# A change to a kernel

A Trainium2 kernel in Tile for eight cores. Each change is traced through the code before it is run; then its result is given, and at the end why.

## The inputs

From the reference program:

~~~python
kernel_name = 'mk_conv_seq_d2_conv_nhwc192_b73fcd'
~~~

The reference program's inputs, by name, type and shape, before any split over the cores:

~~~text
x: bfloat16 [16, 56, 56, 192]
L0_conv_ln1_w: bfloat16 [192]
L0_conv_ln1_b: bfloat16 [192]
L0_conv_qkv_w: bfloat16 [192, 576]
L0_conv_qkv_b: bfloat16 [576]
L0_conv_proj_w: bfloat16 [192, 192]
L0_conv_proj_b: bfloat16 [192]
L0_conv_ln2_w: bfloat16 [192]
L0_conv_ln2_b: bfloat16 [192]
L0_conv_mlp_w1: bfloat16 [192, 768]
L0_conv_mlp_b1: bfloat16 [768]
L0_conv_mlp_w2: bfloat16 [768, 192]
L0_conv_mlp_b2: bfloat16 [192]
L1_conv_x_proj_weight: bfloat16 [4, 44, 192]
L1_conv_dt_projs_weight: bfloat16 [4, 192, 12]
L1_conv_dt_projs_bias: bfloat16 [4, 192]
L1_conv_A_logs: bfloat16 [768, 16]
L1_conv_Ds: bfloat16 [768]
L1_conv_ln_weight: bfloat16 [192]
L1_conv_ln_bias: bfloat16 [192]
~~~

## The kernel

This version passes the check below.

~~~python
import math
from contextlib import ExitStack
import concourse.bass as bass
from concourse import mybir
from concourse.masks import make_identity
F32 = mybir.dt.float32
I32 = mybir.dt.int32
I16 = mybir.dt.int16
BF = mybir.dt.bfloat16
AF = mybir.ActivationFunctionType
OP = mybir.AluOpType
AX = mybir.AxisListType
ET = mybir.EngineType
C = 192
L = 3136
CH = 784
NS = 16
G = 2
LO, HI = slice(0, 64), slice(64, 128)
ALL = slice(0, 128)
def input_shard_spec():
    return {"x": (("core_a", "core_b", "hbm"), None, None, None)}
def kernel(tc, ins, outs):
    Kern(tc, tc.nc, ins, outs[0]).build()
class Kern:
    def __init__(self, tc, nc, ins, out):
        self.tc, self.nc, self.ins, self.out = tc, nc, ins, out
        self.upfront = True
        self.rot = 0
        self.rows_done = 0
    def mm(self, out, lhsT, rhs, start=True, stop=True, **kw):
        self.nc.tensor.matmul(out, lhsT=lhsT, rhs=rhs, start=start, stop=stop, **kw)
    def bank(self, dt=F32):
        return self.psm.tile([128, 512 if dt == F32 else 1024], dt, tag="m", name="pm")
    def acopy(self, out, in_, scale=1.0, bias=None):
        if bias is None:
            self.nc.scalar.activation(out, in_, AF.Copy, scale=scale)
        else:
            self.nc.scalar.activation(out, in_, AF.Identity, scale=scale, bias=bias)
    def ecopy(self, out, in_, bias=None):
        if not self.upfront:
            self.acopy(out, in_, bias=bias)
        elif bias is None:
            self.nc.vector.tensor_copy(out, in_)
        else:
            self.nc.vector.tensor_scalar(out, in_, bias, None, OP.add)
    def build(self):
        tc, nc = self.tc, self.nc
        with ExitStack() as es:
            ec = es.enter_context
            self.cst = ec(tc.tile_pool(name="cst", bufs=1))
            self.dram = ec(tc.tile_pool(name="dram", bufs=1, space=bass.MemoryType.DRAM))
            ec(tc.manual_schedule(engines={ET.PE, ET.Activation, ET.DVE, ET.Pool}))
            self.sp = ec(tc.tile_pool(name="prep", bufs=1))
            self.idf = self.cst.tile([128, 128], F32, name="idf")
            make_identity(nc, self.idf[:])
            psum = tc.tile_pool(name="psum", bufs=8, space=bass.MemoryType.PSUM)
            self.psm = psum.__enter__()
            self.open_l0(4)
            self.setup_first()
            self.plan()
            g0 = self.preps[0]
            rows = [(img, wi) for img in range(2) for wi in (7, 0, 1, 2, 3, 4, 5, 6)]
            gens, self.rest = [self.l0(*r) for r in rows[:-4]], rows[-4:]
            self.interleave(gens, 4, [self.setup_layer0(), self.setup_scan(), self.wait_for_rows(g0)], apart=6)
            for _ in g0:
                pass
            self.ready = 1
            self.close_l0()
            psum.__exit__(None, None, None)
            self.upfront = False
            self.psm = ec(tc.tile_pool(name="psm", bufs=2, space=bass.MemoryType.PSUM))
            self.psb = ec(tc.tile_pool(name="psb", bufs=1, space=bass.MemoryType.PSUM))
            self.ss = ec(tc.tile_pool(name="scan", bufs=1, reuse_waits="tile"))
            for i in range(2):
                self.yN.append(self.ss.tile([128, L], BF, name="yN0") if i == 0 else self.xT[0])
                self.yX.append(self.ss.tile([128, L], BF, name="yX0") if i == 0 else self.xU[0])
            self.yU.append(self.ss.tile([128, L], BF, name="yU0"))
            self.scan_phase(ec)
    def interleave(self, gens, width, extra=(), apart=0):
        gens, extra = list(gens), list(extra)
        live, since = [], apart
        while gens or live or extra:
            if extra and next(extra[0], "end") == "end":
                extra.pop(0)
            since += 1
            while gens and len(live) < width and since >= apart:
                live.append(gens.pop(0))
                since = 0
            live = [g for g in live if next(g, "end") != "end"]
    def wait_for_rows(self, gen):
        while self.rows_done < 3:
            yield
        yield from gen
    def setup_first(self):
        nc, ins, cst = self.nc, self.ins, self.cst
        self.loads = {}
        for wi in (7, 0, 1, 2, 3)[:4]:
            self.load(0, wi)
        w = self.w = lambda n: ins[n][:]
        names = ["ln1w", "ln1b", "ln2w", "ln2b", "projb", "b2"]
        full = ["L0_conv_ln1_w", "L0_conv_ln1_b", "L0_conv_ln2_w", "L0_conv_ln2_b", "L0_conv_proj_b", "L0_conv_mlp_b2"]
        vr = self.lp.tile([18, 192], BF, name="vr")
        for i, n in enumerate(full):
            nc.scalar.dma_start(out=vr[i:i + 1, :], in_=w(n).unsqueeze(0))
        nc.scalar.dma_start(out=vr[6:9, :], in_=w("L0_conv_qkv_b").rearrange("(a c) -> a c", a=3))
        nc.scalar.dma_start(out=vr[9:13, :], in_=w("L1_conv_Ds").rearrange("(a c) -> a c", a=4))
        nc.scalar.dma_start(out=vr[13:17, :], in_=w("L1_conv_dt_projs_bias"))
        nc.scalar.dma_start(out=vr[17:18, :], in_=w("L1_conv_ln_weight").unsqueeze(0))
        names += ["qb", "kb", "vb"] + ["D%d" % k for k in range(4)] + ["dtb%d" % k for k in range(4)] + ["lnw"]
        self.vr = vr
        b1r = self.lp.tile([6, 128], BF, name="b1r")
        nc.scalar.dma_start(out=b1r[:], in_=w("L0_conv_mlp_b1").rearrange("(a c) -> a c", a=6))
        self.b1r = b1r
        vb = cst.tile([128, 2, 18], BF, name="vb")
        vf = cst.tile([128, 2, 18], F32, name="vf")
        b1f = cst.tile([128, 6], F32, name="b1f")
        self.vbt, self.vft, self.b1f = vb, vf, b1f
        col = lambda n: (0 if n[-1] == "L" else 1, names.index(n[:-1]))
        self.vb = lambda n, sl=ALL: vb[sl, col(n)[0], col(n)[1]:col(n)[1] + 1]
        self.vf = lambda n, sl=ALL: vf[sl, col(n)[0], col(n)[1]:col(n)[1] + 1]
        q = w("L0_conv_qkv_w")
        self.qkvl = cst.tile([128, 576], BF, name="qkvl")
        self.qkvu = cst.tile([128, 576], BF, name="qkvu")
        nc.vector.memset(self.qkvu[HI, :], 0.0)
        for t, r, e in ((self.qkvl, slice(0, 128), nc.sync), (self.qkvu[LO, :], slice(128, 192), nc.scalar)):
            e.dma_start(out=t[:, 0:192], in_=q[r, 0:192])
            e.dma_start(out=t[:, 192:256], in_=q[r, 320:384])
            e.dma_start(out=t[:, 256:384], in_=q[r, 192:320])
            e.dma_start(out=t[:, 384:576], in_=q[r, 384:576])
        p = w("L0_conv_proj_w")
        self.prl = cst.tile([128, 256], BF, name="prl")
        self.pru = cst.tile([128, 256], BF, name="pru")
        nc.vector.memset(self.pru[HI, :], 0.0)
        for t, r in ((self.prl, slice(0, 128)), (self.pru[LO, :], slice(128, 192))):
            nc.sync.dma_start(out=t[:, 0:192], in_=p[r, :])
            nc.sync.dma_start(out=t[:, 192:256], in_=p[r, 128:192])
        w1 = w("L0_conv_mlp_w1")
        self.w1l = cst.tile([128, 768], BF, name="w1l")
        self.w1u = cst.tile([128, 768], BF, name="w1u")
        nc.vector.memset(self.w1u[HI, :], 0.0)
        nc.sync.dma_start(out=self.w1l[:], in_=w1[0:128, :])
        nc.scalar.dma_start(out=self.w1u[LO, :], in_=w1[128:192, :])
        w2 = w("L0_conv_mlp_w2").rearrange("(a p) c -> p a c", p=128)
        self.w2 = cst.tile([128, 6, 256], BF, name="w2")
        nc.sync.dma_start(out=self.w2[:, :, 0:192], in_=w2)
        nc.scalar.dma_start(out=self.w2[:, :, 192:256], in_=w2[:, :, 128:192])
        self.xw = self.lp.tile([44, 4, 192], BF, name="xw")
        nc.sync.dma_start(out=self.xw[:], in_=w("L1_conv_x_proj_weight").rearrange("k c d -> c k d"))
        self.dwl = self.lp.tile([128, 4, 12], BF, name="dwl")
        self.dwu = self.lp.tile([64, 4, 12], BF, name="dwu")
        dw = w("L1_conv_dt_projs_weight")
        nc.sync.dma_start(out=self.dwl[:], in_=dw[:, 0:128, :].rearrange("k d r -> d k r"))
        nc.sync.dma_start(out=self.dwu[:], in_=dw[:, 128:192, :].rearrange("k d r -> d k r"))
        self.alg = self.lp.tile([128, 6, 16], BF, name="alg")
        al = w("L1_conv_A_logs").rearrange("(k d) n -> d k n", k=4)
        nc.sync.dma_start(out=self.alg[:, 0:4], in_=al[0:128])
        for j in range(2):
            for e, sl in enumerate((LO, HI)):
                nc.sync.dma_start(out=self.alg[sl, 4 + j], in_=al[128:192, 2 * j + e])
        self.lnbrow = cst.tile([128, 192], BF, name="lnbrow")
        nc.gpsimd.memset(self.lnbrow[:], 0.0)
        nc.sync.dma_start(out=self.lnbrow[0:1, :], in_=w("L1_conv_ln_bias").unsqueeze(0))
        idf = self.idf
        ident = self.ident = cst.tile([128, 128], BF, name="ident")
        nc.vector.tensor_copy(ident[:], idf[:])
        self.mhalf = cst.tile([98, 4], F32, name="mhalf")
        nc.vector.memset(self.mhalf[:], -0.5)
        self.id56 = cst.tile([128, 56], BF, name="id56")
        nc.vector.tensor_copy(self.id56[LO, :], ident[LO, 0:56])
        nc.vector.tensor_copy(self.id56[HI, :], ident[HI, 64:120])
        self.ones = cst.tile([128, 128], BF, name="ones")
        nc.vector.memset(self.ones[:], 1.0)
        cl = self.cl = cst.tile([128, 256], BF, name="cl")
        cu = cst.tile([128, 256], BF, name="cu")
        nc.vector.memset(cl[:], -1.0)
        nc.vector.memset(cu[:], -1.0)
        nc.vector.tensor_scalar(cl[:, 0:128], idf[:], 192.0, -1.0, OP.mult, OP.add)
        for c0 in (128, 192):
            nc.vector.tensor_scalar(cu[LO, c0:c0 + 64], idf[LO, 0:64], 192.0, -1.0, OP.mult, OP.add)
            nc.vector.tensor_scalar(cu[HI, c0:c0 + 64], idf[HI, 64:128], 192.0, -1.0, OP.mult, OP.add)
        self.cun = cst.tile([128, 256], BF, name="cun")
        self.cux = cst.tile([128, 256], BF, name="cux")
        for t, sl, z in ((self.cun, LO, HI), (self.cux, HI, LO)):
            nc.vector.tensor_copy(t[sl, :], cu[sl, :])
            nc.vector.memset(t[z, :], 0.0)
        self.onesu = cst.tile([128, 1], BF, name="onesu")
        nc.vector.memset(self.onesu[LO, :], 1.0)
        nc.vector.memset(self.onesu[HI, :], 0.0)
        self.row1 = cst.tile([128, 98], BF, name="row1")
        nc.vector.memset(self.row1[:], 0.0)
        nc.vector.memset(self.row1[0:1, :], 1.0)
        self.bias = cst.tile([128, 12], F32, name="bias")
        self.xT = [cst.tile([128, L], BF, name="xT%d" % i) for i in range(2)]
        self.xU = [cst.tile([128, L], BF, name="xU%d" % i) for i in range(2)]
        self.yN, self.yX, self.yU = [], [], []
        self.u = [self.sp.tile([128, 7, 2, 64], BF, name="u%d" % i) for i in range(3)]
        self.upar = 0
        self.dc = [self.sp.tile([128, 7, 2, 64], BF, name="dc%d" % i) for i in range(2)]
        self.uT = [self.sp.tile([128, 7, 2, 128], BF, name="uT%d" % i) for i in range(4)]
        self.utpar = 0
        self.uTbusy = [False] * 4
        self.A = cst.tile([128, 6, 16], F32, name="A")
        self.dtb = cst.tile([128, 6], F32, name="dtb")
        self.wdcl = cst.tile([128, 4, 128], BF, name="wdcl")
        self.wdcu = cst.tile([128, 4, 128], BF, name="wdcu")
        self.wdt = cst.tile([128, 4, 256], BF, name="wdt")
        self.diagD = cst.tile([128, 2, 128], BF, name="diagD")
        self.diagW = cst.tile([128, 2, 128], BF, name="diagW")
        self.carry = [cst.tile([128, NS], F32, name="carry%d" % t) for t in range(3)]
    def setup_layer0(self):
        nc = self.nc
        ident, qkvl, qkvu, bias = self.ident, self.qkvl, self.qkvu, self.bias
        p = self.bank(BF)
        nc.tensor.transpose(p[:, 0:18], self.vr[:, 0:128], ident[0:18, 0:18])
        nc.tensor.transpose(p[LO, 18:36], self.vr[:, 128:192], ident[0:18, 0:18])
        nc.tensor.transpose(p[HI, 18:36], self.vr[:, 128:192], ident[0:18, 0:18])
        nc.tensor.transpose(p[:, 36:42], self.b1r[:, :], ident[0:6, 0:6])
        nc.vector.tensor_copy(self.vbt[:].rearrange("p a b -> p (a b)"), p[:, 0:36])
        nc.vector.tensor_copy(self.vft[:].rearrange("p a b -> p (a b)"), p[:, 0:36])
        nc.vector.tensor_copy(self.b1f[:], p[:, 36:42])
        yield
        scale = (C // 6) ** -0.5
        pt = self.bank()
        j = [0]
        def fold(wl, wu, c0, m, vl, vu):
            o = pt[0:m, j[0]:j[0] + 1]
            j[0] += 1
            self.mm(o, wl[:, c0:c0 + m], vl, True, False)
            self.mm(o, wu[:, c0:c0 + m], vu, False, True)
            return o
        bl, bu = self.vb("ln1bL"), self.vb("ln1bU")
        bbf = self.cst.tile([128, 2], BF, name="bbf")
        nc.vector.memset(bbf[HI, 1:2], 0.0)
        o = [fold(qkvl, qkvu, c0, m, bl, bu) for c0, m in ((0, 128), (128, 128), (256, 128), (384, 128), (512, 64))]
        nc.vector.tensor_scalar(bias[:, 0:1], o[0], self.vf("qbL"), scale, OP.add, OP.mult)
        nc.vector.tensor_scalar(bias[LO, 1:2], o[1][LO], self.vf("qbU", LO), scale, OP.add, OP.mult)
        nc.vector.tensor_scalar(bias[HI, 1:2], o[1][HI], self.vf("kbU", HI), None, OP.add)
        nc.vector.tensor_scalar(bias[:, 2:3], o[2], self.vf("kbL"), None, OP.add)
        nc.vector.tensor_scalar(bbf[:, 0:1], o[3], self.vf("vbL"), None, OP.add)
        nc.vector.tensor_scalar(bbf[LO, 1:2], o[4], self.vf("vbU", LO), None, OP.add)
        for d, n, sl in ((qkvl, "ln1wL", ALL), (qkvu, "ln1wU", ALL)):
            nc.vector.tensor_scalar(d[:, 0:192], d[:, 0:192], self.vf(n, sl), scale, OP.mult, OP.mult)
            nc.vector.tensor_scalar(d[:, 192:576], d[:, 192:576], self.vf(n, sl), None, OP.mult)
        yield
        o = [fold(self.prl, self.pru, c0, 128, bbf[:, 0:1], bbf[:, 1:2]) for c0 in (0, 128)]
        nc.vector.tensor_scalar(bias[:, 4:5], o[0], self.vf("projbL"), None, OP.add)
        nc.vector.tensor_scalar(bias[:, 5:6], o[1], self.vf("projbU"), None, OP.add)
        bl, bu = self.vb("ln2bL"), self.vb("ln2bU")
        j0 = j[0]
        for i in range(6):
            fold(self.w1l, self.w1u, i * 128, 128, bl, bu)
        nc.vector.tensor_tensor(bias[:, 6:12], pt[:, j0:j0 + 6], self.b1f[:], OP.add)
        nc.vector.tensor_scalar(self.w1l[:], self.w1l[:], self.vf("ln2wL"), None, OP.mult)
        nc.vector.tensor_scalar(self.w1u[:], self.w1u[:], self.vf("ln2wU"), None, OP.mult)
        yield
    def setup_scan(self):
        nc, ident, idf = self.nc, self.ident, self.idf
        for t in (self.wdcl, self.wdcu, self.wdt, *self.u, *self.dc, *self.uT):
            nc.gpsimd.memset(t[:], 0.0)
        for k in range(4):
            p = self.bank(BF)
            nc.tensor.transpose(p[:, 0:44], self.xw[:, k, 0:128], ident[0:44, 0:44])
            nc.tensor.transpose(p[LO, 64:108], self.xw[:, k, 128:192], ident[0:44, 0:44])
            nc.tensor.transpose(p[HI, 64:108], self.xw[:, k, 128:192], ident[0:44, 0:44])
            nc.tensor.transpose(p[0:12, 128:256], self.dwl[:, k, :], ident[:, :])
            nc.tensor.transpose(p[0:12, 256:320], self.dwu[:, k, :], ident[LO, LO])
            yield
            us = LO if k % 2 == 0 else HI
            for o, ps, wdc in ((0, ALL, self.wdcl), (64, us, self.wdcu)):
                nc.vector.tensor_copy(wdc[ps, k, 0:12], p[ps, o:o + 12])
                nc.vector.tensor_copy(wdc[ps, k, 32:48], p[ps, o + 28:o + 44])
                nc.vector.tensor_copy(wdc[ps, k, 64:80], p[ps, o + 12:o + 28])
            nc.vector.tensor_copy(self.wdt[0:12, k, 0:128], p[0:12, 128:256])
            o = 128 if k % 2 == 0 else 192
            nc.vector.tensor_copy(self.wdt[0:12, k, o:o + 64], p[0:12, 256:320])
            yield
        nc.scalar.activation(self.A[:], self.alg[:], AF.Exp)
        nc.vector.tensor_scalar(self.A[:], self.A[:], -1.0, None, OP.mult)
        nc.vector.tensor_copy(self.dtb[:, 0:4], self.vft[:, 0, 13:17])
        for j in range(2):
            nc.vector.tensor_copy(self.dtb[LO, 4 + j:5 + j], self.vf("dtb%dU" % (2 * j), LO))
            nc.vector.tensor_copy(self.dtb[HI, 4 + j:5 + j], self.vf("dtb%dU" % (2 * j + 1), HI))
        dsum = self.cst.tile([128, 2], F32, name="dsum")
        nc.vector.tensor_reduce(dsum[:], self.vft[:, :, 9:13], axis=AX.X, op=OP.add)
        nc.vector.memset(self.diagD[:, 1], 0.0)
        nc.vector.tensor_scalar(self.diagD[:, 0], idf[:], dsum[:, 0:1], None, OP.mult)
        nc.vector.tensor_scalar(self.diagD[LO, 1], idf[LO, :], dsum[LO, 1:2], None, OP.mult)
        nc.vector.memset(self.diagW[:, 1], 0.0)
        nc.vector.tensor_scalar(self.diagW[:, 0], idf[:], self.vf("lnwL"), None, OP.mult)
        nc.vector.tensor_scalar(self.diagW[LO, 1], idf[LO, :], self.vf("lnwU", LO), None, OP.mult)
        yield
    def open_l0(self, n):
        self._l0 = self.tc.tile_pool(name="l0_%d" % n, bufs=1, **({} if n > 1 else {"reuse_waits": "tile"}))
        self.lp = lp = self._l0.__enter__()
        self.lb = n
        self.l0par = 0
        self.qwl = [lp.tile([128, 8, 64], BF, name="qwl%d" % i) for i in range(n)]
        self.qku = [lp.tile([128, 8, 64], BF, name="qku%d" % i) for i in range(n)]
        self.kel = [lp.tile([128, 4, 8, 49], BF, name="kel%d" % i) for i in range(n)]
        self.keu = [lp.tile([128, 2, 8, 49], BF, name="keu%d" % i) for i in range(n)]
        self.oeu = [lp.tile([128, 7, 59], BF, name="oeu%d" % i) for i in range(n)]
        for i in range(n):
            for t in (self.qwl[i], self.qku[i], self.kel[i], self.keu[i], self.oeu[i]):
                self.nc.gpsimd.memset(t[:], 0.0)
    def close_l0(self):
        self._l0.__exit__(None, None, None)
    def load(self, img, wi):
        nc = self.nc
        x = self.ins["x"]
        h0 = (7 * wi + 3) % 56
        xt = self.lp.tile([98, 4, 256], BF, tag="xt", name="xt", bufs=2 if self.lb == 1 else self.lb)
        for d, f in ((slice(0, 192), slice(0, 192)), (slice(192, 256), slice(128, 192))):
            if wi < 7:
                src = x[img, h0:h0 + 7].rearrange("h w c -> (h w) c").rearrange("(q p) c -> p q c", p=98)
                nc.sync.dma_start(out=xt[:, :, d], in_=src[:, :, f])
            else:
                sa = x[img, 52:56].rearrange("h w c -> (h w) c")[:, f]
                sb = x[img, 0:3].rearrange("h w c -> (h w) c")[:, f]
                nc.sync.dma_start(out=xt[:, 0:2, d], in_=sa[0:196].rearrange("(q p) c -> p q c", p=98))
                nc.sync.dma_start(out=xt[0:28, 2, d], in_=sa[196:224])
                nc.sync.dma_start(out=xt[28:98, 2, d], in_=sb[0:70])
                nc.sync.dma_start(out=xt[:, 3, d], in_=sb[70:168])
        self.loads[(img, wi)] = xt
    def rstd(self, var, scale, eps, n4=4):
        nc, lp = self.nc, self.lp
        v = lp.tile([98, 4], F32, tag="lv", name="lv", bufs=self.lb)
        rt = lp.tile([98, 4], F32, tag="lr", name="lr", bufs=self.lb)
        nc.scalar.activation(v[:], var, AF.Copy, scale=scale, bias=eps)
        yield
        nc.gpsimd.tensor_tensor(rt[:], v[:], self.mhalf[:], OP.pow)
        yield
        return rt
    def ln(self, terms, outl, outu, rdt=BF):
        nc, lp = self.nc, self.lp
        xcl = lp.tile([128, 392], BF, tag="xnl", name="xcl", bufs=self.lb)
        xcu = lp.tile([128, 392], BF, tag="xnu", name="xcu", bufs=self.lb)
        sl = lp.tile([128, 392], BF, tag="sql", name="sql", bufs=self.lb)
        su = lp.tile([128, 392], BF, tag="squ", name="squ", bufs=self.lb)
        for xc, s, cs in ((xcl, sl, slice(0, 128)), (xcu, su, slice(128, 256))):
            p = self.bank()
            for i, (kind, ap) in enumerate(terms):
                wt = {"l": self.cl, "n": self.cun, "x": self.cux}[kind]
                self.mm(p[:, 0:392], wt[:, cs], ap, i == 0, i == len(terms) - 1)
            yield
            self.acopy(xc[:], p[:, 0:392], scale=1.0 / 192.0)
            nc.scalar.activation(s[:], p[:, 0:392], AF.Square, scale=1.0 / 192.0)
        yield
        p = self.bank()
        for q in range(4):
            qs = slice(98 * q, 98 * q + 98)
            self.mm(p[0:98, q:q + 1], sl[:, qs], self.ones[:, 0:1], True, False)
            self.mm(p[0:98, q:q + 1], su[:, qs], self.onesu[:, :], False, True)
        yield
        rt = yield from self.rstd(p[0:98, 0:4], 1.0 / 192.0, 1e-5)
        p = self.bank()
        for q in range(4):
            self.mm(p[:, 98 * q:98 * q + 98], rt[:, q:q + 1].broadcast_to([98, 128]), self.idf[0:98, 0:98])
        yield
        r = lp.tile([128, 392], rdt, tag="rr", name="rr", bufs=self.lb)
        self.acopy(r[:], p[:, 0:392])
        yield
        e = nc.gpsimd if rdt == BF else nc.vector
        e.tensor_mul(outl, xcl[:], r[:])
        e.tensor_mul(outu, xcu[:], r[:])
        yield
    def l0(self, img, wi, nxt=None):
        nc, lp = self.nc, self.lp
        B1, B2 = self.lb, 2 * self.lb
        h0 = (7 * wi + 3) % 56
        if (img, wi) not in self.loads:
            self.load(img, wi)
            yield
        xt = self.loads.pop((img, wi))
        st = lp.tile([98, 4, 6], F32, tag="st", name="st", bufs=B1)
        mv = lp.tile([98, 4, 2], F32, tag="mv", name="mv", bufs=B1)
        for q in range(4):
            nc.vector.bn_stats(st[:, q], xt[:, q, 0:192])
        for q in range(4):
            nc.vector.bn_aggr(mv[:, q], st[:, q])
        p = self.bank(BF)
        for q in range(4):
            nc.tensor.transpose(p[:, q * 98:(q + 1) * 98], xt[:, q, 0:128], self.ident[0:98, 0:98])
        for q in range(4):
            nc.tensor.transpose(p[:, 392 + q * 98:392 + (q + 1) * 98], xt[:, q, 128:256], self.ident[0:98, 0:98])
        yield
        xl = lp.tile([128, 392], BF, tag="xl", name="xl", bufs=B1)
        xu = lp.tile([128, 392], BF, tag="xu", name="xu", bufs=B1)
        self.ecopy(xl[:], p[:, 0:392])
        self.ecopy(xu[:], p[:, 392:784])
        rt = yield from self.rstd(mv[:, :, 1], 1.0, 1e-5)
        xn = xt
        for q in range(4):
            nc.vector.tensor_scalar(xn[:, q], xt[:, q], mv[:, q, 0:1], rt[:, q:q + 1], OP.subtract, OP.mult)
        yield
        p = self.bank(BF)
        for q in range(4):
            nc.tensor.transpose(p[:, q * 98:(q + 1) * 98], xn[:, q, 0:128], self.ident[0:98, 0:98])
        for q in range(4):
            nc.tensor.transpose(p[:, 392 + q * 98:392 + (q + 1) * 98], xn[:, q, 128:256], self.ident[0:98, 0:98])
        yield
        xnl = lp.tile([128, 8, 49], BF, tag="xnl", name="xnl", bufs=B1)
        xnu = lp.tile([128, 8, 49], BF, tag="xnu", name="xnu", bufs=B1)
        for dst, o in ((xnl, 0), (xnu, 392)):
            a3 = p[:, o:o + 392].rearrange("p (r w) -> p r w", w=56)
            d4 = dst[:].rearrange("p j (r c) -> p r j c", c=7)
            self.ecopy(d4[:, :, 0:7], a3[:, :, 3:52].rearrange("p r (j c) -> p r j c", c=7))
            self.ecopy(d4[:, :, 7, 0:4], a3[:, :, 52:56])
            self.ecopy(d4[:, :, 7, 4:7], a3[:, :, 0:3])
        yield
        if nxt is not None:
            self.load(*nxt)
        par = self.l0par % self.lb
        self.l0par += 1
        qwl, qku, kel, keu, oeu = self.qwl[par], self.qku[par], self.kel[par], self.keu[par], self.oeu[par]
        fl = xnl[:].rearrange("p j q -> p (j q)")
        fu = xnu[:].rearrange("p j q -> p (j q)")
        kl = lp.tile([128, 8, 49], BF, tag="sql", name="kl", bufs=B1)
        def proj(c0):
            p = self.bank()
            self.mm(p[:, 0:392], self.qkvl[:, c0:c0 + 128], fl, True, False)
            self.mm(p[:, 0:392], self.qkvu[:, c0:c0 + 128], fu, False, True)
            return p[:, 0:392].rearrange("p (j q) -> p j q", q=49)
        a = proj(128)
        yield
        self.acopy(qku[:, :, 0:49], a, bias=self.bias[:, 1:2])
        a = proj(256)
        yield
        for h in range(2):
            nc.sync.dma_start(out=keu[32 * h:32 * h + 32, h], in_=qku[64 + 32 * h:96 + 32 * h, :, 0:49])
        self.acopy(kl[:], a, bias=self.bias[:, 2:3])
        a = proj(0)
        yield
        for h in range(4):
            nc.sync.dma_start(out=kel[32 * h:32 * h + 32, h], in_=kl[32 * h:32 * h + 32])
        self.acopy(qwl[:, :, 0:49], a, bias=self.bias[:, 0:1])
        oel = lp.tile([128, 7, 59], BF, tag="oel", name="oel", bufs=B1)
        H = lp.tile([128, 2892], BF, tag="H", name="H", bufs=B1)
        vs = [H[0:49, 384 * i:384 * i + 384] for i in range(2)]
        prs = [H[:, 768 + 294 * i:768 + 294 * i + 294].rearrange("p (h k) -> p h k", h=6) for i in range(2)]
        pTs = [H[0:49, 1356 + 768 * i:1356 + 768 * i + 768] for i in range(2)]
        def mm_v(j):
            p = self.bank()
            for e in range(2):
                o = p[0:49, e * 192:(e + 1) * 192]
                self.mm(o, xnl[:, j + e, :], self.qkvl[:, 384:576], True, False)
                self.mm(o, xnu[:, j + e, :], self.qkvu[:, 384:576], False, True)
            return p
        def ev_v(p, i):
            self.acopy(vs[i], p[0:49, 0:384])
            return vs[i].rearrange("p (e c) -> p e c", e=2)
        def mm_s(j):
            p = self.bank()
            for e in range(2):
                sl = slice(64 * e, 64 * e + 64)
                self.mm(p[sl, 0:196], qwl[:, j + e, :], kel[:, :, j + e, :])
                self.mm(p[sl, 196:294], qku[:, j + e, :], keu[:, :, j + e, :])
            return p
        def ev_max(p):
            nm = lp.tile([128, 6], F32, tag="nm", name="nm", bufs=B2)
            nc.vector.tensor_reduce(nm[:], p[:, 0:294].rearrange("p (h k) -> p h k", h=6), axis=AX.X, op=OP.max, negate=True)
            return nm
        def ev_exp(p, nm, i):
            s3 = p[:, 0:294].rearrange("p (h k) -> p h k", h=6)
            pr = prs[i]
            for h in range(6):
                nc.scalar.activation(pr[:, h], s3[:, h], AF.Exp, bias=nm[:, h:h + 1])
            return pr
        def norm(pr):
            es = lp.tile([128, 6], F32, tag="es", name="es", bufs=B2)
            nc.vector.tensor_reduce(es[:], pr, axis=AX.X, op=OP.add)
            nc.vector.reciprocal(es[:], es[:])
            nc.gpsimd.tensor_mul(pr, pr, es[:].unsqueeze(2).broadcast_to([128, 6, 49]))
        def mm_t(pr):
            p = self.bank(BF)
            for h in range(6):
                nc.tensor.transpose(p[0:49, h * 128:(h + 1) * 128], pr[:, h], self.ident[:, :])
            return p
        def ev_t(p, i):
            self.ecopy(pTs[i], p[0:49, 0:768])
            return pTs[i].rearrange("p (h q) -> p h q", h=6)
        def mm_o(p, i, v, pT):
            for h in range(6):
                sl = slice(32 * (h % 4), 32 * (h % 4) + 32)
                for e in range(2):
                    c0 = 256 * (h // 4) + 128 * i + 64 * e
                    self.mm(p[sl, c0:c0 + 49], v[:, e, 32 * h:32 * h + 32], pT[:, h, 64 * e:64 * e + 49])
        for j in (0, 4):
            p = mm_v(j)
            yield
            va = ev_v(p, 0)
            p = mm_s(j)
            yield
            nm = ev_max(p)
            yield
            pa = ev_exp(p, nm, 0)
            p = mm_v(j + 2)
            yield
            vb_ = ev_v(p, 1)
            norm(pa)
            p = mm_s(j + 2)
            yield
            nm = ev_max(p)
            yield
            pb = ev_exp(p, nm, 1)
            p = mm_t(pa)
            yield
            ta = ev_t(p, 0)
            norm(pb)
            yield
            p = mm_t(pb)
            yield
            tb = ev_t(p, 1)
            yield
            p = self.bank()
            mm_o(p, 0, va, ta)
            mm_o(p, 1, vb_, tb)
            yield
            c0 = 7 * j + 3
            for dst, sl, o in ((oel, ALL, 0), (oeu, LO, 256)):
                src = p[sl, o:o + 256].rearrange("p (a q) -> p a q", a=4)[:, :, 0:49].rearrange("p a (r c) -> p a r c", c=7)
                self.ecopy(dst[sl, :, c0:c0 + 28].rearrange("p r (a c) -> p a r c", c=7), src)
        yield
        nc.gpsimd.tensor_copy(oel[:, :, 0:3], oel[:, :, 56:59])
        nc.gpsimd.tensor_copy(oeu[:, :, 0:3], oeu[:, :, 56:59])
        yield
        x1l = lp.tile([128, 392], BF, tag="x1l", name="x1l", bufs=B1)
        x1u = lp.tile([128, 392], BF, tag="x1u", name="x1u", bufs=B1)
        for x1, x0, c0, b in ((x1l, xl, 0, 4), (x1u, xu, 128, 5)):
            p = self.bank()
            self.mm(p[:, 0:392], self.ident[:, :], x0[:], True, False)
            self.mm(p[:, 0:392], self.prl[:, c0:c0 + 128], oel[:, :, 0:56], False, False)
            self.mm(p[:, 0:392], self.pru[:, c0:c0 + 128], oeu[:, :, 0:56], False, True)
            yield
            self.ecopy(x1[:], p[:, 0:392], bias=self.bias[:, b:b + 1])
        yield
        x2l = lp.tile([128, 392], BF, tag="sql", name="x2l", bufs=B1)
        x2u = lp.tile([128, 392], BF, tag="squ", name="x2u", bufs=B1)
        yield from self.ln([("l", x1l[:]), ("n", x1u[:])], x2l[:], x2u[:])
        hf = H[:, 0:2352]
        h1 = hf.rearrange("p (a b) -> p a b", a=6)
        for i in range(6):
            p = self.bank()
            self.mm(p[:, 0:392], self.w1l[:, i * 128:(i + 1) * 128], x2l[:], True, False)
            self.mm(p[:, 0:392], self.w1u[:, i * 128:(i + 1) * 128], x2u[:], False, True)
            if i % 2 == 1:
                yield
            self.acopy(h1[:, i], p[:, 0:392], bias=self.bias[:, 6 + i:7 + i])
        yield
        nc.scalar.activation(hf, hf, AF.Gelu)
        yield "heavy"
        pieces = [(0, 7, h0)] if wi < 7 else [(0, 4, 52), (4, 7, 0)]
        for c0, x1 in ((0, x1l), (128, x1u)):
            p = self.bank()
            self.mm(p[:, 0:392], self.ident[:, :], x1[:], True, False)
            for i in range(6):
                self.mm(p[:, 0:392], self.w2[:, i, c0:c0 + 128], h1[:, i], False, i == 5)
            yield
            for a, b, d in pieces:
                s = p[:, 56 * a:56 * b]
                if c0 == 0:
                    self.ecopy(self.xT[img][:, 56 * d:56 * (d + b - a)], s, bias=self.vf("b2L"))
                else:
                    self.ecopy(self.xU[img][LO, 56 * d:56 * (d + b - a)], s[LO], bias=self.vf("b2U", LO))
                    self.ecopy(self.xU[img][HI, 0:L].rearrange("p (w h) -> p h w", h=56)[:, d:d + b - a],
                               s[HI].rearrange("p (r w) -> p r w", w=56), bias=self.vf("b2U", HI))
        self.rows_done += 1
        yield
    def tview(self, buf, k, c, r0, nr):
        if k % 2 == 0:
            o = (14 * c + r0) * 56
            return buf[:, o:o + nr * 56].rearrange("p (r w) -> p r w", w=56)
        v = buf[:, 0:L].rearrange("p (h w) -> p w h", w=56)
        return v[:, 14 * c + r0:14 * c + r0 + nr, :]
    def plan(self):
        self.groups, self.blocks, self.preps = [], [], []
        def add(img, c, tiles):
            gi = len(self.groups)
            self.groups.append((img, c, tiles))
            self.preps.append(self.prep(gi))
            for t in tiles:
                self.blocks.append((gi, t))
        add(0, 0, [("T", 0)])
        add(0, 0, [("U", 0, 1), ("T", 1)])
        for c in range(1, 4):
            add(0, c, [("T", 0), ("U", 0, 1), ("T", 1)])
        for c in (3, 2, 1, 0):
            add(0, c, [("T", 3), ("U", 2, 3), ("T", 2)])
        for c in range(4):
            add(1, c, [("T", 0), ("U", 0, 1), ("T", 1)])
        for c in (3, 2):
            add(1, c, [("T", 3), ("U", 2, 3), ("T", 2)])
        for c in (1, 0):
            add(1, c, [("T", 3), ("U", 2, 3)])
        for c in (1, 0):
            add(1, c, [("T", 2)])
        self.res = [dict() for _ in self.groups]
    def prep(self, gi):
        nc, sp = self.nc, self.sp
        img, c, tiles = self.groups[gi]
        res = self.res[gi]
        XT, XU = self.xT[img], self.xU[img]
        ks = []
        for t in tiles:
            for k in t[1:]:
                if k not in ks:
                    ks.append(k)
        for k in ks:
            dc = self.dc[k % 2]
            for hf in range(2):
                p = self.bank()
                o = p[:, 0:392]
                self.mm(o, self.wdcl[:, k], self.tview(XT, k, c, 7 * hf, 7), True, False)
                o0 = c * CH + 392 * hf
                us = LO if gi == 0 else ALL
                self.mm(o, self.wdcu[us, k], XU[us, o0:o0 + 392], False, True)
                yield
                self.acopy(dc[:, :, hf, 0:56], o.rearrange("p (s w) -> p s w", w=56))
            cd = self.dram.tile([NS, CH], BF, tag="cd%d" % (k % 2), name="cd", bufs=3)
            for hf in range(2):
                nc.sync.dma_start(out=cd[:, 392 * hf:392 * hf + 392].rearrange("n (s w) -> n s w", w=56), in_=dc[32:48, :, hf, 0:56])
            yield
            bt = sp.tile([128, 7, NS], F32, tag="bt%d" % (k % 2), name="bt", bufs=3)
            p = self.bank()
            for s in range(7):
                self.mm(p[:, s * NS:(s + 1) * NS], dc[:, s].rearrange("p e w -> p (e w)"), self.ident[:, 64:80])
            yield
            self.acopy(bt[:].rearrange("p s n -> p (s n)"), p[:, 0:7 * NS])
            res[k] = (dc, cd, bt)
        dts = []
        for t in tiles:
            dt = sp.tile([128, CH], F32, tag="dt", name="dt", bufs=5)
            dts.append(dt)
            ti = t[1] if t[0] == "T" else 4 + t[1] // 2
            for hf in range(2):
                p = self.bank()
                sl = slice(392 * hf, 392 * hf + 392)
                if t[0] == "T":
                    self.mm(p[:, 0:392], self.wdt[:, t[1], 0:128], res[t[1]][0][:, :, hf, 0:56])
                else:
                    for e, k in enumerate(t[1:]):
                        self.mm(p[:, 0:392], self.wdt[:, k, 128:256], res[k][0][:, :, hf, 0:56], e == 0, e == 1)
                yield
                self.acopy(dt[:, sl], p[:, 0:392], bias=self.dtb[:, ti:ti + 1])
        for dt in dts:
            nc.scalar.activation(dt[:], dt[:], AF.Softplus)
        yield "heavy"
        us_ = []
        for t, dt in zip(tiles, dts):
            u = self.u[self.upar % 3]
            self.upar += 1
            us_.append(u)
            o = u[:].rearrange("p s e w -> p e s w")[:, :, :, 0:56]
            xv = self.tview(XT, t[1], c, 0, 14) if t[0] == "T" else self.tview(XU, 0, c, 0, 14)
            nc.gpsimd.tensor_tensor(o, dt[:].rearrange("p (e s w) -> p e s w", e=2, s=7),
                                    xv.rearrange("p (e s) w -> p e s w", e=2), OP.mult)
            yield
        yield
        yield
        for t, dt, u in zip(tiles, dts, us_):
            slot = self.utpar % 4
            self.utpar += 1
            while self.uTbusy[slot]:
                yield "wait"
            self.uTbusy[slot] = True
            p = self.bank(BF)
            for s in range(7):
                nc.tensor.transpose(p[:, s * 128:(s + 1) * 128], u[:, s].rearrange("p e w -> p (e w)"), self.ident[:, :])
            yield
            uT = self.uT[slot]
            for e, ps in enumerate((LO, HI)):
                self.acopy(uT[ps, :, e, :], p[ps, 0:896].rearrange("p (s d) -> p s d", s=7))
            res[t] = (dt, uT, slot)
        yield
    def make_diag(self, bt, n, idx):
        nc = self.nc
        d = self.ss.tile([128, 7, 56], BF, tag="dg", name="dg", bufs=26)
        if idx % 4 != 3:
            nc.gpsimd.tensor_tensor(d[:], self.id56[:].unsqueeze(1).broadcast_to([128, 7, 56]),
                                    bt[:, :, n:n + 1].broadcast_to([128, 7, 56]), OP.mult)
        else:
            for s in range(7):
                nc.scalar.activation(d[:, s], self.id56[:], AF.Copy, scale=bt[:, s, n:n + 1])
        return d
    def scan_phase(self, ec):
        nc, sp, tc = self.nc, self.ss, self.tc
        blocks, groups = self.blocks, self.groups
        nb = len(blocks)
        its = [(bi, n) for bi in range(nb) for n in range(NS)]
        T = len(its)
        atile, btile, htile, gtile, ytile, cbc, dgt = {}, {}, {}, {}, {}, {}, {}
        didx = [0]
        done, queued = set(), []
        LC, LD, LE, LB = 6, 6, 4, 2
        self.fq = []
        state = {"cool": 0}
        self.open_l0(1)
        rest = self.rest
        self.load(*rest[0])
        l0q = [self.l0(*r, rest[i + 1] if i + 1 < len(rest) else None) for i, r in enumerate(rest)]
        due = [i for i, (bi, n) in enumerate(its) if groups[blocks[bi][0]][0] == 1][0] - 56
        state.update(credit=0.0, units=len(rest) * 52)
        def l0_unit():
            v = next(l0q[0], "end")
            state["units"] -= 1
            if v != "end":
                return v
            l0q.pop(0)
            if not l0q:
                self.close_l0()
                self.lp = ec(tc.tile_pool(name="fin", bufs=1, reuse_waits="tile"))
                self.lb = 2
                self.yN[1:], self.yX[1:] = [self.xT[0]], [self.xU[0]]
                self.yU.append(self.lp.tile([128, L], BF, name="yU1"))
        def final_unit():
            while self.fq:
                v = next(self.fq[0], "end")
                if v != "end":
                    return v
                self.fq.pop(0)
            return None
        def prep_to(gi):
            while self.ready <= min(gi, len(groups) - 1):
                while groups[self.ready][0] == 1 and l0q:
                    l0_unit()
                for v in self.preps[self.ready]:
                    assert v != "wait", "blocks in preparation exceed the buffers"
                self.ready += 1
        def prep_unit(gi):
            if self.ready >= len(groups) or self.ready > gi + (2 if len(groups[self.ready][2]) == 1 else 1):
                return None
            if groups[self.ready][0] == 1 and l0q:
                return None
            v = next(self.preps[self.ready], "end")
            if v == "end":
                self.ready += 1
                return None
            return v
        def info(i):
            bi, n = its[i]
            gi, t = blocks[bi]
            img, c, _ = groups[gi]
            return bi, n, gi, t, img, c, self.res[gi]
        def stage_c(i):
            bi, n, gi, t, img, c, res = info(i)
            cb = sp.tile([128, G, CH], BF, tag="cb", name="cb", bufs=4)
            for k, us in ((t[1], ALL),) if t[0] == "T" else zip(t[1:], (LO, HI)):
                m = us.stop - us.start
                nc.sync.dma_start(out=cb[us], in_=res[k][1][n:n + G].unsqueeze(0).broadcast_to([m, G, CH]))
            cbc[i // G] = cb
        def stage_d(i):
            bi, n, gi, t, img, c, res = info(i)
            for k in t[1:]:
                if (gi, k, n) not in dgt:
                    dgt[(gi, k, n)] = self.make_diag(res[k][2], n, didx[0])
                    didx[0] += 1
        def stage_e(i):
            bi, n, gi, t, img, c, res = info(i)
            a = sp.tile([128, CH], F32, tag="a", name="a", bufs=5)
            ti = t[1] if t[0] == "T" else 4 + t[1] // 2
            nc.scalar.activation(a[:], res[t][0][:], AF.Exp, scale=self.A[:, ti, n:n + 1])
            atile[i] = a
        def stage_b(i):
            bi, n, gi, t, img, c, res = info(i)
            uT = res[t][1]
            b = self.psb.tile([128, 1024], F32, tag="b", name="b", bufs=2)
            for s in range(7):
                for e in range(2):
                    c0 = 120 + 392 * e + 56 * s
                    if t[0] == "T":
                        self.mm(b[:, c0:c0 + 56], uT[:, s, e, :], dgt[(gi, t[1], n)][:, s])
                    else:
                        for k, us in zip(t[1:], (LO, HI)):
                            self.mm(b[us, c0:c0 + 56], uT[:, s, e, us], dgt[(gi, k, n)][:, s])
            btile[i] = b
            if n == NS - 1:
                self.uTbusy[res[t][2]] = False
        def cidx(t):
            return 2 if t[0] == "U" else t[1] % 2
        def stage_s(i):
            bi, n, gi, t, img, c, res = info(i)
            if n % G == 0:
                htile[i // G] = sp.tile([128, G, CH], BF, tag="h", name="h", bufs=4)
            h = htile[i // G]
            a, b = atile.pop(i), btile.pop(i)
            rev = t[1] >= 2
            first = c == (3 if rev else 0)
            sl = slice(None, None, -1) if rev else slice(None)
            init = 0.0 if first else self.carry[cidx(t)][:, n:n + 1]
            nc.vector.tensor_tensor_scan(h[:, n % G, :][:, sl], a[:, :][:, sl], b[:, 120:904][:, sl], init, OP.mult, OP.add)
        def stage_g(i):
            bi, n, gi, t, img, c, res = info(i)
            q = i // G
            h = htile.pop(q)
            rev = t[1] >= 2
            if c != (0 if rev else 3):
                e = 0 if rev else CH - 1
                nc.scalar.activation(self.carry[cidx(t)][:, n + 1 - G:n + 1].unsqueeze(2), h[:, :, e:e + 1], AF.Copy)
            g = sp.tile([128, G, CH], BF, tag="g", name="g", bufs=4)
            eng = nc.vector if q % 4 == 3 else nc.gpsimd
            eng.tensor_mul(g[:].rearrange("p g l -> p (g l)"), h[:].rearrange("p g l -> p (g l)"), cbc.pop(q)[:].rearrange("p g l -> p (g l)"))
            gtile[q] = g
        def stage_y(i):
            bi, n, gi, t, img, c, res = info(i)
            acc = self.yU[img] if t[0] == "U" else (self.yN, self.yX)[t[1] % 2][img]
            cs = slice(c * CH, (c + 1) * CH)
            if n == 0:
                y = ytile[bi] = self.psb.tile([128, 1024], F32, tag="y", name="y", bufs=1)
                w = None
                if t[1] == 0:
                    w, src = (self.diagD[:, 0], self.xT[img]) if t[0] == "T" else (self.diagD[:, 1], self.xU[img])
                elif t[1] >= 2:
                    w, src = self.ident[:, :], acc
                if w is not None:
                    self.mm(y[:, 64:512], w, src[:, c * CH:c * CH + 448], True, False)
                    self.mm(y[:, 512:848], w, src[:, c * CH + 448:c * CH + 784], True, False)
            y = ytile[bi]
            g = gtile[i // G]
            start = n == 0 and t == ("T", 1)
            stop = n == NS - 1
            self.mm(y[:, 64:512], self.ident[:, :], g[:, n % G, 0:448], start, stop)
            self.mm(y[:, 512:848], self.ident[:, :], g[:, n % G, 448:784], start, stop)
            if n == NS - 1:
                self.acopy(acc[:, cs], ytile.pop(bi)[:, 64:848])
                done.add((img, c, t))
                if img == 1 and t[-1] in (2, 3):
                    for cc in (3, 2, 1, 0):
                        if cc not in queued and (1, cc, ("T", 2)) in done and (1, 0, ("T", 3)) in done and (1, 0, ("U", 2, 3)) in done:
                            queued.append(cc)
                            self.fq += [self.final(1, cc, hf) for hf in range(2)]
                if t == ("T", 2):
                    if img == 0 and c == 0:
                        self.fq += [self.final(img, cc, hf) for cc in range(4) for hf in range(2)]
        if True:
            prep_to(0)
            LY = 7
            for i in range(-LC, T + LY + 1):
                j = i + LC
                if j < T and j % G == 0:
                    prep_to(blocks[its[j][0]][0])
                    stage_c(j)
                j = i + LD
                if 0 <= j < T:
                    stage_d(j)
                if 0 <= i < T:
                    stage_s(i)
                j = i + LB
                if 0 <= j < T:
                    stage_b(j)
                if 0 <= i < T:
                    gi = blocks[its[i][0]][0]
                    if state["cool"] > 0:
                        state["cool"] -= 1
                    else:
                        v = [prep_unit(gi)]
                        if len(groups[gi][2]) < 2:
                            v.append(prep_unit(gi))
                        if l0q:
                            state["credit"] += max(0.3, state["units"] / max(1, due - i))
                            while l0q and state["credit"] >= 1.0:
                                v.append(l0_unit())
                                state["credit"] -= 1.0
                        else:
                            v.append(final_unit())
                        if "heavy" in v:
                            state["cool"] = 2
                j = i - 1
                if 0 <= j < T and j % G == G - 1:
                    stage_g(j)
                j = i - LY
                if 0 <= j < T:
                    stage_y(j)
                j = i + LE
                if 0 <= j < T:
                    stage_e(j)
            self.upfront = True
            self.interleave(self.fq, 2)
    def final(self, img, c, hf):
        nc, tc, lp = self.nc, self.tc, self.lp
        o = c * CH + hf * 392
        r0 = 14 * c + 7 * hf
        tr = lambda buf, ps: buf[ps, 0:L].rearrange("p (w h) -> p h w", h=56)[:, r0:r0 + 7, :]
        yN, yX, yU = self.yN[img], self.yX[img], self.yU[img]
        fl = lp.tile([128, 392], BF, tag="sql", name="fl", bufs=2)
        fu = lp.tile([128, 392], BF, tag="squ", name="fu", bufs=2)
        yield from self.ln([("l", yN[:, o:o + 392]), ("l", tr(yX, ALL)),
                            ("n", yU[:, o:o + 392]), ("x", tr(yU, ALL))], fl[:], fu[:], F32)
        ot = lp.tile([98, 4, 192], BF, tag="ot", name="ot", bufs=2)
        for q in range(0, 4, 2):
            p = self.bank()
            for e in range(2):
                pp = p[0:98, e * 192:(e + 1) * 192]
                a = fl[:, :].rearrange("p (t q) -> p q t", q=4)[:, q + e]
                b = fu[:, :].rearrange("p (t q) -> p q t", q=4)[:, q + e]
                self.mm(pp, self.row1[:, :], self.lnbrow[:, :], True, False)
                self.mm(pp[:, 0:128], a, self.diagW[:, 0], False, False)
                self.mm(pp[:, 128:192], b, self.diagW[:, 1, 0:64], False, True)
            yield
            self.acopy(ot[:, q:q + 2].rearrange("p q c -> p (q c)"), p[0:98, 0:384])
        yield
        dst = self.out.rearrange("(r i) h w c -> i r (h w) c", i=2)[img, :, o:o + 392]
        dst = dst.rearrange("r (p q) c -> p r (q c)", q=4)
        yield from self.gather(ot, dst)
    def gather(self, ot, dst):
        nc, tc, lp = self.nc, self.tc, self.lp
        every = lp.tile([98, 8, 768], BF, tag="every", name="every", bufs=1)
        with tc.collective(replica_groups=[list(range(8))], shared_outs=[every[:]], sems=1) as cc:
            (recv,) = cc.sems
            cc.remote_dma_broadcast_einops(every[:], ot[:].rearrange("p q c -> p (q c)"), remote_sem=recv, repeat="R p f -> S p R f")
            for _ in range(0 if self.upfront else 6):
                yield
            cc.wait_inc(recv, 16, acquire=[every[:]])
        nc.sync.dma_start(out=dst, in_=every[:])
        yield
~~~

## The check

Each version is built for the chip and then run in the instruction-level simulator with its race detector on. The run must end, and the outputs must be finite and agree with the reference within bounds. A version can fail by a data race, a semaphore race, a deadlock, NaN or inf, wrong values, a read of memory that it has not written, or a refusal by the build. The simulator fills memory that was never written with NaN and refuses most reads of bytes that still belong to an earlier tile. Tile gives a tile its slot at its first write; tiles of one tag take their slots in the order in which the code first writes them, while other ready work may be reordered; a deadlock over slots is found when the kernel is built. The race detector takes semaphore waits and drains, with what follows from them, as order. Queue order serves between TensorE's matmuls and transposes, except in the row-tile case below; on another engine it does not order a compute instruction's write after an earlier compute instruction's read, whatever the distance. It also counts as data races, when nothing orders them, two engines on one PSUM bank and 32-partition quadrant, reads included; two matmuls from different row tiles of one tiling mode into one bank and quadrant; and two Pool instructions in which different Q7 cores both read or both write the same 16 partitions, the cores being counted from each operand's start partition. A wait on an engine's compute instruction covers its earlier compute instructions. Most reads of SBUF or PSUM bytes last written under another tensor's name are refused, padding included.

## Change 1, to the kernel above

~~~diff
--- before.py
+++ after.py
@@ -692,7 +692,7 @@
         didx = [0]
         done, queued = set(), []
         LC, LD, LE, LB = 6, 6, 4, 2
-        self.fq = []
+        self.fq, self.sends = [], []
         state = {"cool": 0}
         self.open_l0(1)
         rest = self.rest
@@ -862,6 +862,9 @@
                                 state["credit"] -= 1.0
                         else:
                             v.append(final_unit())
+                            if len(self.fq) > 2:
+                                v.append(final_unit())
+                            self.send_unit()
                         if "heavy" in v:
                             state["cool"] = 2
                 j = i - 1
@@ -874,7 +877,12 @@
                 if 0 <= j < T:
                     stage_e(j)
             self.upfront = True
-            self.interleave(self.fq, 2)
+            live = []
+            while self.fq or live or self.sends:
+                while self.fq and len(live) < 2:
+                    live.append(self.fq.pop(0))
+                live = [g for g in live if next(g, "end") != "end"]
+                self.send_unit()
     def final(self, img, c, hf):
         nc, tc, lp = self.nc, self.tc, self.lp
         o = c * CH + hf * 392
@@ -885,8 +893,10 @@
         fu = lp.tile([128, 392], BF, tag="squ", name="fu", bufs=2)
         yield from self.ln([("l", yN[:, o:o + 392]), ("l", tr(yX, ALL)),
                             ("n", yU[:, o:o + 392]), ("x", tr(yU, ALL))], fl[:], fu[:], F32)
-        ot = lp.tile([98, 4, 192], BF, tag="ot", name="ot", bufs=2)
+        dst = self.out.rearrange("(r i) h w c -> i r (h w) c", i=2)[img, :, o:o + 392]
+        dst = dst.rearrange("r (p q) c -> p r (q c)", q=4)
         for q in range(0, 4, 2):
+            ot = lp.tile([98, 2, 192], BF, tag="ot", name="ot", bufs=6)
             p = self.bank()
             for e in range(2):
                 pp = p[0:98, e * 192:(e + 1) * 192]
@@ -896,18 +906,19 @@
                 self.mm(pp[:, 0:128], a, self.diagW[:, 0], False, False)
                 self.mm(pp[:, 128:192], b, self.diagW[:, 1, 0:64], False, True)
             yield
-            self.acopy(ot[:, q:q + 2].rearrange("p q c -> p (q c)"), p[0:98, 0:384])
-        yield
-        dst = self.out.rearrange("(r i) h w c -> i r (h w) c", i=2)[img, :, o:o + 392]
-        dst = dst.rearrange("r (p q) c -> p r (q c)", q=4)
-        yield from self.gather(ot, dst)
+            self.acopy(ot[:].rearrange("p q c -> p (q c)"), p[0:98, 0:384])
+            self.sends.append(self.gather(ot, dst[:, :, q * 192:(q + 2) * 192]))
+        yield
+    def send_unit(self):
+        if self.sends and next(self.sends[0], "end") == "end":
+            self.sends.pop(0)
     def gather(self, ot, dst):
         nc, tc, lp = self.nc, self.tc, self.lp
-        every = lp.tile([98, 8, 768], BF, tag="every", name="every", bufs=1)
+        every = lp.tile([98, 8, 384], BF, tag="every", name="every", bufs=2)
         with tc.collective(replica_groups=[list(range(8))], shared_outs=[every[:]], sems=1) as cc:
             (recv,) = cc.sems
             cc.remote_dma_broadcast_einops(every[:], ot[:].rearrange("p q c -> p (q c)"), remote_sem=recv, repeat="R p f -> S p R f")
-            for _ in range(0 if self.upfront else 6):
+            for _ in range(5):
                 yield
             cc.wait_inc(recv, 16, acquire=[every[:]])
         nc.sync.dma_start(out=dst, in_=every[:])
~~~

### Trace

**1. Hunks in order.**
- `scan_phase` adds the list `self.sends`.
- The loop's `else` branch may call `final_unit()` twice when `len(self.fq) > 2`, then calls `send_unit()`.
- The tail replaces `interleave(self.fq, 2)` with a loop of at most two live finals and one `send_unit()` per round.
- In `final`, `dst` moves up and `ot` becomes `[98, 2, 192]`, allocated per half with `bufs=6`. Each half appends a gather to `sends`.
- `send_unit` is new and advances `sends[0]` only.
- `every` becomes `[98, 8, 384]`, `bufs=2`. The gather always yields 5 times between broadcast and wait.

**2. Shapes and indices.** `ot` holds 2·192 = 384 columns, and `acopy` writes 384 from `p[0:98, 0:384]`. At q=0 the slice is `dst[:, :, 0:384]`, and at q=2 it is 384:768. Together they cover the 768 columns the old store wrote. `every` is [98, 8, 384], matching `dst` as p, r, (q c). All of `ot` is written by the copy before the broadcast reads it. Values and written bytes are in order.

**3. Space.** `ot` goes from 2·1536 = 3072 to 6·768 = 4608 bytes per partition. `every` stays at 12288 bytes. Growth is 1536 bytes in pool `fin`, which is small; no total is formed.

**4. Operand legality.** `acopy` reads PSUM and writes SBUF bf16 on ScalarE, as before. `fl`, `fu` and the matmuls are unchanged. Nothing new is illegal here.

**5. Units per final.** `ln` yields 2 (halves) + 1 + 1 + 2 (`rstd`) + 1 + 1 + 1 = 9 times. In `final`, the q=0 matmuls end unit 10. Unit 11 does the first `acopy` and append, then the q=2 matmuls. Unit 12 does the second `acopy` and append, then yields. The "end" costs nothing because `final_unit` pops and loops on. So a final takes 12 units and yields two `ot` tiles.

**6. Calls per gather.** The first call traces the broadcast. There are five yields in the `for`, then one after the store, and the seventh call returns "end". So a gather costs 7 `send_unit` calls, and only one gather is in progress. One final makes 14 calls of send work in 12 units, or in only 6 iterations at double speed. Can the queue outgrow six `ot` slots?

**7. Image 0 by hand.** At `("T", 2)`, c=0, eight finals enter `fq`. Count active iterations t=1, 2, ...; cool iterations skip finals and sends alike. While `len(fq)` is 8 down to 3, two units run per iteration, so finals 0 to 5 run double. Final m writes both `ot` tiles at t = 6m+6: tiles 0,1 at 6; 2,3 at 12; 4,5 at 18; 6,7 at 24; 8,9 at 30; 10,11 at 36. Gather s starts at t = 6+7s: 6, 13, 20, 27, 34, 41.

**8. Slot test.** Tile k needs the slot of tile k−6.
- k=6 at 24 needs broadcast 0 (6).
- k=7 at 24 needs broadcast 1 (13).
- k=8 and k=9 at 30 need broadcasts 2 (20) and 3 (27).
- k=10 at 36 needs broadcast 4 (34).
- k=11 at 36 needs broadcast 5, which is traced at 41.

At t=36 tiles 5 to 10 hold all six slots and none has had its broadcast traced. Is the length condition really met there? Final 5 starts at t=31, where the pop leaves three entries, and 3 > 2, so yes. The first write of tile 11 comes before, in code order, the instruction that frees a slot for it.

**9. Can broadcast 5 run ahead?** The schedule is manual for PE, Activation, DVE and Pool, so ScalarE stops at the `acopy` of tile 11. The broadcast goes ahead only if its issuing queue reaches it without ScalarE. The printed lines do not name that queue. The old six yields between broadcast and wait suggest an in-order engine, likely Pool.

**10. PE after t=36.** Bank tag "m" has `bufs=2` here. The q=2 bank of final 5 is evacuated by the blocked `acopy` itself. Final 6 runs at single speed: unit 1 at t=37 takes one bank and unit 2 at t=38 takes another. With one bank held by the blocked copy and the other awaiting ScalarE's evacuation in unit 2, PE stops no later than the units of t=38. Prep banks only bring that forward. `stage_y` of t=38 comes after the units, so it is not reached.

**11. Pool before t=41.** `fq` was filled in `stage_y` with i ≡ 6 mod 16, since j ends in 15 and i = j+7. So t=1 is i ≡ 7, and without cool iterations t=40 is i = 46 relative, where `stage_g(45)` runs with q=22. As 22 % 4 = 2, it is a Pool multiply. Tag "g" has `bufs=4`, so it needs g of q=18, whose last reader is `stage_y(37)` at i=44, t=38. PE cannot get there by step 10. Pool stops at t=40, before broadcast 5 at t=41. That closes a cycle: ScalarE on the `ot` slot, the slot on broadcast 5, Pool on the g slot, PE on ScalarE's evacuation. Cool iterations add more scan work before the broadcast and so more need of `a` tiles from ScalarE.

**12. If the broadcast were on SP.** SP is not in the manual list, so it could be reordered ahead. Gather 5 then needs an `every` slot from gather 3, whose wait is traced at t=32. In that case the cycle would not close by these lines.

**13. `every` and semaphores.** Gathers run strictly one after another in `sends`, each within its own `tc.collective` with `sems=1` and a wait of 16. Two `every` slots alternate, and the store reads one after the acquire. No second increment source appears in the printed lines. How the collective guards a peer's slot is not printed.

**14. Tail.** Two finals in step append four sends per 13 rounds, while fewer than two gathers finish. With four finals, tiles 6 and 7 come at round 25 and gathers 0 and 1 start at 11 and 18, so that closes unless a backlog is carried in. The image 0 case comes earlier.

**15. Weighing.** The main finding is the twelfth `ot` write traced five active iterations before the broadcast that frees its slot, with ScalarE, PE and Pool in fixed order. The likely outcome is a slot deadlock found at build. The doubt is the unprinted queue of the broadcast; on a freely reordered queue the version would probably pass.

Verdict before the run: it deadlocks (chance of passing: 27 in 100).

### Result

The version deadlocked.

~~~text
concourse.bass_interp.DeadlockException: Deadlock detected!
Tile cb_20550 (needed by I-20551, InstDMACopy from kernel.py::749) is waiting for a slot of tag 'cb' (without tag= or offset=, a tile's tag is its name) of pool 'scan' (bufs=4); all of that tag's slots are held by cb_20263, cb_20339, cb_20402, cb_20473.
Tile ot_20495 (needed by I-20503, InstActivation from kernel.py::37) is waiting for a slot of tag 'ot' (without tag= or offset=, a tile's tag is its name) of pool 'fin' (bufs=6); all of that tag's slots are held by ot_19823, ot_20047, ot_20079, ot_20251, ot_20283, ot_20461.
Tile pm_20573 (needed by I-20574, InstMatmult from kernel.py::32) is waiting for a slot of tag 'm' of pool 'psm' (bufs=2); all of that tag's slots are held by pm_20496, pm_20541.
If the tiles on a line above must be live at the same time, raise bufs= for their tag or give some of them another tag.
Core 0, ins I-20504, InstActivation from kernel.py::798 deadlocked waiting for instruction I-20503, InstActivation from kernel.py::37 to start in instruction I-20504
Core 0, ins I-20510, InstActivation from kernel.py::761 deadlocked waiting for instruction I-20504, InstActivation from kernel.py::798 to start in instruction I-20510
Core 0, ins I-20512, InstActivation from kernel.py::683 deadlocked waiting for instruction I-20510, InstActivation from kernel.py::761 to start in instruction I-20512
Core 0, ins I-20513, InstActivation from kernel.py::683 deadlocked waiting for instruction I-20512, InstActivation from kernel.py::683 to start in instruction I-20513
Core 0, ins I-20514, InstActivation from kernel.py::683 deadlocked waiting for instruction I-20513, InstActivation from kernel.py::683 to start in instruction I-20514
Core 0, ins I-20549, InstActivation from kernels/kernel.
~~~

## Trying a fix

Steps 8 to 11 found this fault. The message fits: all 6 slots of `ot` are held while ot_20495 waits, ScalarE stops at I-20503, and pm_20573 and cb_20550 queue behind it. A repair can bound `self.sends` before another `ot` write, without holding a bank.

~~~diff
--- before.py
+++ after.py
@@ -897,4 +897,6 @@
         dst = dst.rearrange("r (p q) c -> p r (q c)", q=4)
         for q in range(0, 4, 2):
+            while len(self.sends) > 4:
+                yield
             ot = lp.tile([98, 2, 192], BF, tag="ot", name="ot", bufs=6)
             p = self.bank()
~~~

At most four gathers are pending when a half passes the gate. One other live final can add one, so the write sees at most five and the broadcast of the tile six earlier is already traced. The gate holds no bank, and `send_unit()` runs in both loops, so it opens. No space is added. The remaining risk is a fault hidden so far, such as order between gathers now that `every` has two slots. Chance of passing: 77 in 100.

The patched version passed the check.

The pass confirms that the gate ends the slot deadlock; it was not run on a chip. The cure is real: a final holds back its next `ot` while more than four gathers are in `self.sends`. It gives up part of the doubled pace, since units of `final_unit()` then only yield. More `bufs` for `ot`, at a cost in space, is another place. The run also bears out the two `every` slots for the check.

## Why change 1 failed

The check's text gives one half of the rule: tiles of one tag are first written in code order. The other half is that a slot frees only after its tile's last use, here its last reader. A reader traced after the write that waits for its slot can still run, but not if it waits in turn on that write, through a queue in fixed order or through data or slots. Before the change, `yield from self.gather` traced each final's broadcast before the `ot` of two finals later, which needs its slot.

On a chip. The build stops while the instructions are being ordered, so no program exists and nothing reaches a chip.

The trace in hindsight. The forecast before the run was right. Steps 5 to 8 decided it, and their counts hold.

Step 11, "Pool stops at t=40", is likely false: no g tile waits in the message. A `cb` tile waits instead, which fits t=38, and its slot needs the product traced there, a Pool multiply: q=21 by step 11's count, q=22 with the two cool iterations that follow the "heavy" of the next group's prep. The message fits the second count, since ScalarE's `dg` copies (line 683) come right after I-20510. By that count step 11's multiply at t=40 is q=23, which runs on DVE and not on Pool. Pool was likely held earlier, by `dg` tiles that must follow ScalarE's blocked ones.

Step 9 guessed the broadcast's queue from the yields; `cc.wait_inc` executes nothing by default, so they show no in-order engine. The deadlock makes step 12's freely reordered queue unlikely. Step 14's tail was not reached by the failing version; the patched version ran through it and passed.

To carry over. When a consumer is moved out of its producer's line into a list that drains one at a time, count in loop trips when each tile's first write and the reader that frees its slot are traced, at the fastest producer rate. For every tile beyond `bufs`, a freeing reader traced first is safe on this count. One traced later deadlocks if it is held, directly or through other engines, behind the write that waits for its slot, and a manual schedule makes that likely.
